# A change to a kernel

A Trainium2 kernel in raw Bass. Each change is traced through the code before it is run; then its result is given, and at the end why.

## The inputs

The reference program's inputs, by name, type and shape:

~~~text
L0_attn_x: float32 [8, 1024, 128]
L0_attn_qkv_w: float32 [128, 384]
L0_attn_qkv_b: float32 [384]
L0_attn_gate_w: float32 [128, 128]
L0_attn_gate_b: float32 [128]
L0_attn_ln_g: float32 [128]
L0_attn_ln_b: float32 [128]
L0_ffn_router_w: float32 [8, 128]
L0_ffn_router_b: float32 [8]
L0_ffn_temperature: float32 [1]
L0_ffn_wg: float32 [8, 128, 256]
L0_ffn_wp: float32 [8, 128, 256]
L0_ffn_wo: float32 [8, 256, 128]
~~~

## The kernel

This version passes the check below. Parts that the changes do not touch are left out, as marked.

~~~python
from contextlib import ExitStack
import concourse.bass as bass
from concourse import mybir
F32 = mybir.dt.float32
F32R = mybir.dt.float32r
BF16 = mybir.dt.bfloat16
I32 = mybir.dt.int32
U32 = mybir.dt.uint32
ALU = mybir.AluOpType
ACT = mybir.ActivationFunctionType
AX_X = mybir.AxisListType.X
LN_EPS = 1e-5
# ... lines 13 to 17 left out
def sparse_block_kernel(nc, x, qkv_w, qkv_b, gate_w, gate_b, ln_g, ln_b,
                        router_w, router_b, temperature, wg, wp, wo, out):
    P = nc.NUM_PARTITIONS
    B, T, D = x.shape
    E, _, FF = wg.shape
    C = T // P
    NT = B * C
    G = 4
    GW = G * P
    NG = NT // G
    GB = C // G
    D1 = D + 1
    FB = FF // P
    NTOK = NT * P
    K = E - 1
    K2 = 2 * K
    W = 2 * P
    NBLOCK = NT // 2 + K - 1
    PAIRS = (NT - K + 1) // 2
    SINGLES = NT + K - 1 - 2 * PAIRS
# ... lines 38 to 43 stand in the diff
    GATE_UP, TOKEN, GATE_LOW, SLOT_UP = range(2 * D, 2 * D + 4)
    ROW_UP, ROW = 2 * D + 2, 2 * D + 4
    NOWHERE = 2 * NBLOCK * W
    LV, V1 = E + D1, slice(E, E + D1)
    HIGH, LOW, DOWN = slice(0, 2 * FF), slice(2 * FF, 4 * FF), slice(4 * FF, 4 * FF + FB * D)
    W_EXPERT = DOWN.stop
    assert D == P and C == 8 and GB == 2 and FB == 2 and K * NT <= 512
    x_view = x.rearrange("b (c p) d -> b p c d", p=P)
# ... lines 52 to 61 stand in the diff
        return sum(width(m) == 2 for m in range(n))
    def gone_after(n):
        return 16 * sum(width(m) for m in range(n % NB, n + 1, NB))
    with ExitStack() as ctx:
        def sb(name, shape, dt=F32):
            return ctx.enter_context(nc.sbuf_tensor(name, shape, dt))
        def sem(name):
            return ctx.enter_context(nc.semaphore(name))
        def steps(names):
            return [sem(name) for name in names.split()]
        rows = sb("rows", [P, NT, ROW])
        with ExitStack() as late:
            def last_use(name, shape, dt=F32):
                return late.enter_context(nc.sbuf_tensor(name, shape, dt))
# ... lines 76 to 87 stand in the diff
        ident = sb("ident", [P, P])
        ones = sb("ones", [P, P])
        causal = sb("causal", [P, P])
        minus = sb("minus", [P, P])
        blank = sb("blank", [P, ROW])
# ... lines 93 to 142 left out
        top1, top2, rank1, rank2, is_low, first_low, second_low, gate_scale = (
            score[:].rearrange("p t e -> p (t e)")[:, a * NT:(a + 1) * NT] for a in range(8))
        class_no = sb("class_no", [P, K])
# ... lines 146 to 157 stand in the diff
        single_from = sb("single_from", [1, 2, K + 1])
        pair_end = sb("pair_end", [1, K])
        pair_len = sb("pair_len", [1, K - 1])
        row_tile = sb("row_tile", [1, 2, NE], I32)
        before_class = sb("before_class", [K2, K2])
        ones_h = sb("ones_h", [P, P], BF16)
        tile_h = sb("tile_h", [K2, P], BF16)
        before_h = sb("before_h", [P, P], BF16)
        cls = sb("cls", [P, 2, NT])
        member = sb("member", [P, 2, K, NT], BF16)
        placed = sb("placed", [P, 2, NT, K])
        tile_sum = sb("tile_sum", [NT, K2], BF16)
        class_sum = sb("class_sum", [K2, 1], I32)
        class_tiles = sb("class_tiles", [K2, 1], I32)
# ... lines 172 to 176 left out
        in_later = on_placed[:, 0:2 * NE * (K - 1)].rearrange("o (a n k) -> o a n k", a=2, k=K - 1)
        single_later = on_placed[:, 500:500 + 2 * SINGLES * (K + 1)].rearrange("o (a n k) -> o a n k", a=2, k=K + 1)
        single_part = on_placed[:, 700:700 + 2 * SINGLES * (K - 1)].rearrange("o (a n k) -> o a n k", a=2, k=K - 1)
        pair_part = rB[0:1].rearrange("o t e -> o (t e)")[:, 0:2 * NE * (K - 1)]\
            .rearrange("o (a n k) -> o a n k", a=2, k=K - 1)
        assert 500 >= 2 * NE * (K - 1) and 700 >= 500 + 2 * SINGLES * (K + 1) and 2 * K * NT >= 700 + 2 * SINGLES * (K - 1)
        spare = rA[0:1].rearrange("o t e -> o (t e)")
        entry_cls = spare[:, 0:2 * NPACK * PACK].rearrange("o (a n) -> o a n", a=2)
        shifted = spare[:, 2 * NPACK * PACK:4 * NPACK * PACK].rearrange("o (r k) -> o r k", k=PACK)
        pair_sum_s = spare[:, 200:200 + 2 * NE].rearrange("o (a n) -> o a n", a=2)
        tile_f = spare[:, 300:300 + 2 * NE].rearrange("o (a n) -> o a n", a=2)
        single_cls, single_tile, change = (
            spare[:, at:at + 2 * SINGLES].rearrange("o (a n) -> o a n", a=2) for at in (400, 430, 460))
        assert 4 * NPACK * PACK <= 200 and 2 * NE <= 100 and 2 * SINGLES <= 30
        powers = sb("powers", [1, PACK])
# ... lines 192 to 197 stand in the diff
                return early.enter_context(nc.sbuf_tensor(name, shape, dt))
            th = first("th", [P, GW])
# ... lines 200 to 205 left out
            ktok = first("ktok", [P, G, P])
            scores = first("scores", [P, 2, G, P])
# ... lines 208 to 219 stand in the diff
            "stat_step var_ready sqrt_out scale_ready z_act z_dve z_pool zT_ready zT_act zT_dve base_done")
        lv_ready = [sem(f"lv_ready{g}") for g in range(NG)]
        (v_biased, w_lv_ready, lv_act, lv_dve) = steps("v_biased w_lv_ready lv_act lv_dve")
        ew_loaded = [sem(f"ew_loaded{e}") for e in range(E)]
        (route_dve, route_act, route_pe) = steps("route_dve route_act route_pe")
        (projections_rounded, projections_divided, z_rounded, z_divided) = steps(
            "projections_rounded projections_divided z_rounded z_divided")
        (g_ready, k_ready, q_ready, th_done, kg_done, ek_done, eq_done, kp_done, qp_done) = steps(
            "g_ready k_ready q_ready th_done kg_done ek_done eq_done kp_done qp_done")
        (a_ready, a_masked, kt_ready, kt_saved, s_ready, s_saved, o_ready, den_step, row_done,
         o_half, half_step, o_chunk, chunk_step) = steps(
            "a_ready a_masked kt_ready kt_saved s_ready s_saved o_ready den_step row_done "
            "o_half half_step o_chunk chunk_step")
        (whole_loaded, w_rounded, w_divided, class_counted, pack_ready, gate_step, gates_summed, gates_inverted) = steps(
            "whole_loaded w_rounded w_divided class_counted pack_ready gate_step gates_summed gates_inverted")
        row_in = [sem(f"row_in{q}") for q in range(NB)]
        row_out = [sem(f"row_out{q}") for q in range(NB)]
# ... lines 237 to 255 left out
        turn_bank = {g: 4 + at for at, line in enumerate(TURN_BANKS) for g in line}
        lv_bank = {g: 2 * at for at, line in enumerate(LV_BANKS) for g in line}
        turned_before = {g: line[i] for line in TURN_BANKS for i, g in enumerate(line[1:])}
        lv_before = {g: line[i] for line in LV_BANKS for i, g in enumerate(line[1:])}
        assert all(sorted(sum(lines, ())) == list(range(NG)) for lines in (
# ... lines 261 to 263 left out
        def col_summed(s):
            return COL_SHIFTED + ROUND * s + 1
        RANKED_STEP = col_summed(SINKHORN_ITERS - 1) + 14
# ... lines 267 to 280 stand in the diff
        def z_high(n):
            return group(n % 2, z_split)
# ... lines 283 to 290 left out
        PE_WIDE = PE_SLOTS + 1
        def states_before(n):
# ... lines 293 to 303 stand in the diff
            for b in range(B):
                sp.dma_start(rows[:, b * C:(b + 1) * C, BASE], x_view[b]).then_inc(x_in[b], 16)
            def load_expert(e):
                sp.dma_start(w_expert[:, e, LOW][:, 0:FF], wg[e]).then_inc(ew_loaded[e], 16)
                sp.dma_start(w_expert[:, e, LOW][:, FF:2 * FF], wp[e]).then_inc(ew_loaded[e], 16)
                sp.dma_start(w_expert[:, e, DOWN].rearrange("p (b d) -> p b d", b=FB),
                             wo[e].rearrange("(b p) d -> p b d", p=P)).then_inc(ew_loaded[e], 16)
            load_expert(0)
            sp.wait_ge(const_ready, NCONST)
            sp.dma_start(by_lower.rearrange("(n p) r -> p n r", p=P),
                         blank[:].unsqueeze(1).to_broadcast([P, 2 * (NBLOCK + 1), ROW])).then_inc(lower_cleared, 16)
            sp.dma_start(by_upper.rearrange("(n p) r -> p n r", p=P),
                         blank[:, 0:ROW_UP].unsqueeze(1).to_broadcast([P, 2 * (NBLOCK + 1), ROW_UP])).then_inc(upper_cleared, 16)
            def load_row(n, source, columns):
# ... lines 318 to 328 stand in the diff
                    sp.wait_ge(landed, NE)
                sp.dma_start(row[:, q, 0:tiles, 0:columns],
                             source.rearrange("(t p) r -> p t r", p=P)[:, bass.ds(first, tiles), :]).then_inc(row_in[q], 16)
# ... lines 332 to 344 stand in the diff
        @block.gpsimd
        def _(pool):
            pool.memset(ones[:], 1.0).then_inc(const_ready, 1)
            pool.memset(ident[:], 0.0).then_inc(const_ready, 1)
            pool.memset(minus[:], -1.0 / P).then_inc(const_ready, 1)
            pool.memset(minus_one[:], -1.0).then_inc(const_ready, 1)
            pool.memset(causal[:], 1.0).then_inc(const_ready, 1)
            pool.memset(ones_h[:], 1.0).then_inc(const_ready, 1)
            pool.memset(tile_h[:], float(W)).then_inc(const_ready, 1)
            pool.memset(before_h[:], 1.0).then_inc(const_ready, 1)
            pool.memset(before_class[:], 1.0).then_inc(const_ready, 1)
            def count_up(target, pattern, base, per_partition=0):
                return pool.iota(target, pattern=pattern, base=base, channel_multiplier=per_partition,
                                 allow_small_or_imprecise_dtypes=True).then_inc(const_ready, 1)
# ... lines 359 to 361 left out
            pool.memset(blank[:], 0.0).then_inc(const_ready, 1)
            pool.memset(lv[:, :, LV - 1], 1.0).then_inc(const_ready, 1)
            pool.wait_ge(const_ready, NCONST - 7)
            pool.affine_select(out=ident[:], in_=ident[:], compare_op=ALU.not_equal, fill=1.0, base=0,
                               pattern=[[-1, P]], channel_multiplier=1).then_inc(const_ready, 1)
            pool.affine_select(out=causal[:], in_=causal[:], compare_op=ALU.is_ge, fill=0.0, base=0,
                               pattern=[[1, P]], channel_multiplier=-1).then_inc(const_ready, 1)
            pool.affine_select(out=before_h[:], in_=before_h[:], compare_op=ALU.is_ge, fill=0.0, base=-1,
                               pattern=[[1, P]], channel_multiplier=-1).then_inc(const_ready, 1)
            pool.affine_select(out=before_class[:], in_=before_class[:], compare_op=ALU.is_ge, fill=0.0, base=-1,
                               pattern=[[1, K2]], channel_multiplier=-1).then_inc(const_ready, 1)
            count_up(blank[:, TOKEN:TOKEN + 1].bitcast(U32), [[1, 1]], NOWHERE)
            count_up(blank[:, SLOT_UP:SLOT_UP + 1].bitcast(U32), [[1, 1]], NOWHERE)
            pool.wait_ge(const_ready, NCONST - 1)
            pool.memset(before_class[0:K, K:K2], 0.0).then_inc(const_ready, 1)
            pool.wait_ge(v_loaded, 16 * 4)
            pool.wait_ge(const_ready, NCONST)
# ... lines 379 to 391 left out
            pool.wait_ge(w_loaded, 16 * 4)
# ... lines 393 to 408 left out
            for k in range(PACK):
                pool.memset(powers[:, k:k + 1], float(E ** k)).then_inc(pack_ready, 1)
# ... lines 411 to 417 left out
            pool.memset(before_wide[:], 1.0).then_inc(pack_ready, 1)
            pool.wait_ge(pack_ready, PACK + 5)
            for a in range(2):
                pool.affine_select(out=before_wide[:, a], in_=before_wide[:, a], compare_op=ALU.is_ge, fill=0.0,
                                   base=a * K - 1, pattern=[[1, K + 1]], channel_multiplier=-1).then_inc(pack_ready, 1)
            pool.wait_ge(pack_ready, PACK + 7)
            pool.memset(before_wide[0:K, 1], 0.0).then_inc(pack_ready, 1)
# ... lines 425 to 438 left out
            pool.wait_ge(route_dve, RANKED_STEP)
# ... lines 440 to 447 left out
            pool.tensor_tensor(top2, top2, second_low, ALU.subtract)
            gate(pool.tensor_tensor(top1, top1, first_low, ALU.subtract))
# ... lines 450 to 454 left out
            pool.tensor_tensor(rows[:, :, GATE_LOW], first_low, gate_scale, ALU.mult)
            gate(pool.tensor_tensor(rows[:, :, GATE_UP], second_low, gate_scale, ALU.mult))
            pool.wait_ge(lower_cleared, 16)
            pool.wait_ge(route_dve, SLOTS_STEP)
            for n in range(NG):
# ... lines 460 to 466 stand in the diff
                for k in range(width(n)):
                    pool.wait_ge(y_saved, tiles_before(n) + k + 1)
                    pool.indirect_dma_start(by_upper, bass.IndirectOffsetOnAxis(
                        ap=row[:, q, k, SLOT_UP:SLOT_UP + 1].bitcast(U32), axis=0),
                        row[:, q, k, 0:ROW_UP], None, bounds_check=NBLOCK * W - 1, oob_is_err=False)\
                        .then_inc(row_out[q], 16)
                if n >= AHEAD:
                    pool.wait_ge(row_out[(n - AHEAD) % NB], gone_after(n - AHEAD))
                    pool.sem_inc(landed, 1)
            for n in range(NE - AHEAD, NE):
                pool.wait_ge(row_out[n % NB], gone_after(n))
# ... lines 478 to 486 left out
            for n in range(2 * NE - NB, 2 * NE):
                pool.wait_ge(row_out[n % NB], gone_after(n))
        @block.scalar
        def _(act):
# ... lines 491 to 493 left out
            act.dma_start(g_col[:], ln_g.rearrange("(p a) -> p a", a=1)).then_inc(v_loaded, 16)
            act.dma_start(b_col[:], ln_b.rearrange("(p a) -> p a", a=1)).then_inc(v_loaded, 16)
            act.dma_start(w_raw[:, WV], qkv_w[:, 2 * D:3 * D]).then_inc(v_loaded, 16)
            act.dma_start(bias_row[:, WV], qkv_b[2 * D:3 * D].partition_broadcast(P)).then_inc(v_loaded, 16)
# ... lines 498 to 505 left out
            act.wait_ge(const_ready, NCONST)
# ... lines 507 to 519 left out
            act.dma_start(w_raw[:, 0:2 * D], qkv_w[:, 0:2 * D]).then_inc(w_loaded, 16)
            act.dma_start(w_raw[:, WG], gate_w).then_inc(w_loaded, 16)
            normalise(0)
            act.dma_start(bias_row[:, 0:2 * D], qkv_b[0:2 * D].partition_broadcast(P)).then_inc(w_loaded, 16)
            act.dma_start(bias_row[:, WG], gate_b.partition_broadcast(P)).then_inc(w_loaded, 16)
# ... lines 525 to 566 left out
            def exp_query(n):
                act.wait_ge(q_ready, n + 1)
# ... lines 569 to 592 left out
            def round_expert(e):
                act.wait_ge(ew_loaded[e], 48)
                act.activation(w_split[:, e, HIGH], w_expert[:, e, LOW], ACT.Copy).then_inc(w_rounded, 1)
            def round_z(n):
                act.wait_ge(q_ready, n - 1)
                act.activation(z_high(n), group(n), ACT.Copy).then_inc(z_rounded, 1)
            tanh_gate(0)
            act.wait_ge(route_dve, SHIFTED)
# ... lines 601 to 604 left out
            act.wait_ge(route_dve, COL_SHIFTED)
# ... lines 606 to 634 left out
            for n in range(EARLY, NG):
# ... lines 636 to 639 left out
                if SPLIT <= n + 2 < NG:
# ... lines 641 to 647 left out
                save_state(n, 2)
                if ahead:
                    relu_key(n + 1)
# ... lines 651 to 657 stand in the diff
                if width(n) == 1:
                    act.activation(w_plain[:, n % 2, 0:2 * FF], w_whole[:, bass.ds(number, 1), :].rearrange("p a f -> p (a f)"),
                                   ACT.Copy).then_inc(w_copied, 1)
                else:
                    act.activation(w_now[:, n % 2, :], w_split[:, bass.ds(number, 1), 0:4 * FF].rearrange("p a f -> p (a f)"),
                                   ACT.Copy).then_inc(w_copied, 1)
            def round_xT(n):
# ... lines 665 to 669 left out
                act.activation(xT_high[:, n % 2], psum[:, 6 + n % 2, 0:W], ACT.Copy).then_inc(xT_rounded, 1)
            def save_relu(n):
                if n >= 2:
                    act.wait_ge(h_done, n - 1)
                if width(n) == 1:
                    act.wait_ge(u_up, n + 1)
                    act.activation(relu[:, n % 2, 0:FF], psum[:, 2 * (n % 2), 0:FF], ACT.Relu).then_inc(relu_done, 1)
# ... lines 677 to 706 stand in the diff
                        act.wait_ge(w_divided, E)
                        copy_weights(n + 4, expert(1, i + 4 - NE))
        @block.vector
        def _(dve):
            def chain_on(signal):
                count = [0]
                def step(ins):
                    count[0] += 1
                    ins.then_inc(signal, 1)
                def link(ins):
                    step(ins)
                    dve.wait_ge(signal, count[0])
                return count, step, link
# ... lines 720 to 774 left out
            chain, step, link = chain_on(route_dve)
# ... lines 776 to 799 left out
            def divide_projections():
                dve.wait_ge(projections_rounded, 1)
                dve.tensor_tensor(w_low[:, REST], w_in[:, REST], w_high[:, REST].bitcast(F32), ALU.subtract).then_inc(projections_divided, 1)
            def divide_z(n):
                dve.wait_ge(z_rounded, n - SPLIT + 1)
                dve.tensor_tensor(z_low(n), group(n), z_high(n).bitcast(F32), ALU.subtract).then_inc(z_divided, 1)
            def mask(n):
                dve.wait_ge(a_ready, n + 1)
                dve.tensor_tensor(scores[:, n % 2], psum[:, 4, :].rearrange("p (g t) -> p g t", g=G),
                                  causal[:].unsqueeze(1).to_broadcast([P, G, P]), ALU.mult).then_inc(a_masked, 1)
            def finish(n):
# ... lines 811 to 818 left out
                for t in range(G):
                    acc = rows[:, n * G + t, BASE]
                    dve.scalar_tensor_tensor(acc, o[:, t // 2, t % 2, 0:D], rden[:, t:t + 1], acc,
                                             ALU.mult, ALU.add).then_inc(row_done, 1)
            def finish_half(n, half):
# ... lines 824 to 830 left out
                dve.tensor_scalar(den[:, ks].unsqueeze(2), o[:, :, D:D1], DEN_EPS, None, ALU.add).then_inc(half_step, 1)
# ... lines 832 to 835 left out
                for k in range(2):
                    t = 2 * half + k
                    acc = rows[:, n * G + t, BASE]
                    dve.scalar_tensor_tensor(acc, o[:, k, 0:D], rden[:, t:t + 1], acc, ALU.mult, ALU.add)\
                       .then_inc(row_done, 1)
            def finish_last(c):
                dve.wait_ge(o_chunk, c + 1)
# ... lines 843 to 847 left out
                dve.wait_ge(base_done, NG)
                acc = rows[:, (NG - 1) * G + c, BASE]
                dve.scalar_tensor_tensor(acc, o[:, 0:D], rden[:, c:c + 1], acc, ALU.mult, ALU.add)\
                   .then_inc(row_done, 1)
# ... lines 852 to 890 left out
            def top(shares, vmax, vrank):
# ... lines 892 to 903 left out
            def members():
# ... lines 905 to 908 left out
                step(dve.tensor_scalar(cls[:, 0, :], v64[:], -1.0, float(E), ALU.mult, ALU.add))
                link(dve.tensor_scalar(cls[:, 1, :], u64[:], -1.0, float(E - 1), ALU.mult, ALU.add))
                link(dve.tensor_tensor(member[:], cls[:].unsqueeze(2).to_broadcast([P, 2, K, NT]),
                                       class_no[:].unsqueeze(1).unsqueeze(3).to_broadcast([P, 2, K, NT]),
                                       ALU.is_equal))
                assert chain[0] == MEMBER_STEP, chain[0] - MEMBER_STEP
            def tile_sums():
                dve.wait_ge(route_pe, PE_COUNTS)
                link(dve.tensor_copy(tile_sum[:], psum[0:NT, ROUTE_BANK, COUNT]))
                assert chain[0] == TILE_SUM_STEP
            def class_bounds():
                dve.wait_ge(route_pe, PE_CLASSES)
                link(dve.tensor_scalar(class_sum[:], psum[0:K2, ROUTE_BANK, COUNT][:, 0:1], float(W - 1), None, ALU.add))
                link(dve.tensor_scalar(class_tiles[:], class_sum[:], W.bit_length() - 1, None, ALU.arith_shift_right))
                dve.tensor_copy(class_tilesf[:], class_tiles[:]).then_inc(class_counted, 1)
# ... lines 924 to 929 stand in the diff
            def slots():
                dve.wait_ge(route_pe, PE_SLOTS)
                for a, bank in PLACES:
                    link(dve.tensor_tensor(placed[:, a].rearrange("p t k -> p k t"),
                                           psum[:, bank, 0:K * NT].rearrange("p (k t) -> p k t", k=K),
                                           member[:, a], ALU.mult))
                assert chain[0] == PLACED_STEP, chain[0] - PLACED_STEP
                link(dve.tensor_reduce(slot[:], placed[:], AX_X, ALU.add))
                step(dve.tensor_copy(slot_u[:], slot[:, 0, :]))
                link(dve.tensor_copy(rows[:, :, SLOT_UP].bitcast(U32), slot[:, 1, :]))
                assert chain[0] == SLOTS_STEP, chain[0] - SLOTS_STEP
# ... lines 941 to 1015 left out
            def pair_bounds():
                link(dve.tensor_scalar(pair_sum[:], class_sum[:], -float(P), None, ALU.add))
                link(dve.tensor_scalar(pair_no[:], pair_sum[:], W.bit_length() - 1, None, ALU.arith_shift_right))
                link(dve.tensor_copy(pairs_f[:], pair_no[:]))
# ... lines 1020 to 1025 stand in the diff
                dve.wait_ge(o_ready, EARLY + 1)
                dve.wait_ge(route_pe, PE_WIDE)
                link(dve.tensor_copy(bounds[:].rearrange("o w a k -> o (w a k)"), psum[0:1, 7, WIDE]))
            pairs_to, singles_to = bounds[:, 0], bounds[:, 1]
            entry_pairs, entry_singles = slice(0, PAIRS), slice(PAIRS, NE)
            def over_entries(values, count):
                return values.unsqueeze(2).to_broadcast([1, 2, count, values.shape[2]])
            def over_classes(values, classes):
                return values.unsqueeze(1).unsqueeze(3).to_broadcast([1, 2, values.shape[1], classes])
            def class_lengths():
                step(dve.tensor_tensor(len_s[:], singles_to[:, :, 1:], singles_to[:, :, 0:K], ALU.subtract))
                link(dve.tensor_tensor(blocks_before[:], pairs_to, singles_to, ALU.add))
                step(dve.tensor_tensor(len_b[:], blocks_before[:, :, 1:], blocks_before[:, :, 0:K], ALU.subtract))
# ... lines 1039 to 1044 left out
            def pair_places():
# ... lines 1046 to 1051 left out
            def single_places():
# ... lines 1053 to 1057 left out
                link(dve.tensor_reduce(single_tile, single_part, AX_X, ALU.add))
                link(dve.tensor_tensor(single_tile, single_tile, len_b[:, :, 0:1].to_broadcast([1, 2, SINGLES]), ALU.add))
                step(dve.tensor_scalar(single_tile, single_tile, -1.0, 2.0, ALU.add, ALU.mult))
                link(dve.tensor_tensor(single_cls, single_cls, entry_cls[:, :, entry_singles], ALU.subtract))
                step(dve.tensor_tensor(change, single_cls, single_later[:, :, :, 0], ALU.mult))
                link(dve.tensor_tensor(single_tile, single_tile, tile_f[:, :, entry_singles], ALU.subtract))
            def choose_singles():
                step(dve.tensor_tensor(entry_cls[:, :, entry_singles], entry_cls[:, :, entry_singles], change, ALU.add))
                link(dve.tensor_tensor(single_tile, single_tile, single_later[:, :, :, 0], ALU.mult))
                link(dve.tensor_tensor(tile_f[:, :, entry_singles], tile_f[:, :, entry_singles], single_tile, ALU.add))
                link(dve.scalar_tensor_tensor(change, tile_f[:, :, entry_singles], -2.0 * NBLOCK, single_later[:, :, :, K],
                                              ALU.add, ALU.mult))
# ... lines 1070 to 1075 stand in the diff
                link(dve.tensor_reduce(packed[:], shifted, AX_X, ALU.add))
                step(dve.tensor_copy(packed_no[:], packed[:]))
# ... lines 1078 to 1090 stand in the diff
                else:
                    finish_half(n - 1, 0)
                    if n == EARLY + 1:
# ... lines 1094 to 1099 left out
                if n + 1 < NG:
                    gate_key(n + 1)
                    if SPLIT <= n + 2 < NG:
                        divide_z(n + 2)
                    query(n + 1)
                if n - 1 in SPLIT_AFTER:
                    divide_expert(SPLIT_AFTER[n - 1])
                if n in TABLES:
# ... lines 1108 to 1116 stand in the diff
                    if n >= 2:
                        dve.wait_ge(u_up, n - 1)
                    dve.tensor_copy(xT_plain[:, n % 2, 0:P], psum[:, 6 + n % 2, 0:P]).then_inc(xT_ready, 1)
                    return
                dve.wait_ge(xT_rounded, pairs_before(n) + 1)
                dve.tensor_tensor(xT_low[:, n % 2], psum[:, 6 + n % 2, 0:W], xT_high[:, n % 2].bitcast(F32),
                                  ALU.subtract).then_inc(xT_ready, 1)
            def product(n):
# ... lines 1125 to 1133 left out
                dve.tensor_tensor(hT[:, n % 3].rearrange("p f t -> p (f t)"), relu[:, n % 2],
                                  psum[:, 2 * (n % 2) + 1, :], ALU.mult).then_inc(h_done, 1)
            def save_y(n):
                dve.wait_ge(wo_done, n + 1)
                by = (GATE_LOW, GATE_UP)[n // NE]
                for k in range(width(n)):
                    target = row[:, n % NB, k, BASE]
                    dve.scalar_tensor_tensor(target, psum[:, 4 + n % 2, k * D:(k + 1) * D],
                                             row[:, n % NB, k, by:by + 1], target, ALU.mult, ALU.add)\
                       .then_inc(y_saved, 1)
            for a in range(2):
                n0 = a * NE
                rest_xT(n0)
# ... lines 1147 to 1153 stand in the diff
                    if 0 <= i + 1 < NE:
                        save_y(n + 1)
                    if i + 4 < NE:
                        rest_xT(n + 4)
        @block.tensor
        def _(pe):
            pe.wait_ge(rw_loaded, 16 * 3)
            pe.wait_ge(const_ready, NCONST)
# ... lines 1162 to 1236 left out
            def project(n, what):
# ... lines 1238 to 1257 left out
                if what == "q":
                    if n <= EARLY:
                        pe.wait_ge(kg_done, n + 1)
                    elif n == EARLY + 1:
                        pe.wait_ge(route_dve, PLACED_STEP)
                    else:
                        pe.wait_ge(qp_done, n)
                    product(psum[:, bank_q(n), :], WQ).then_inc(q_ready, 1)
            def out_chunk(n, c):
                b, cb = n // GB, G * (n % GB) + c
                if c == 0:
                    pe.wait_ge(a_masked, n + 1)
                    if n > 0:
                        pe.wait_ge(row_done, n * G)
# ... lines 1272 to 1279 left out
                if n == NG - 1:
                    last.then_inc(o_chunk, 1)
# ... lines 1282 to 1294 left out
            def route_maxima():
                pe.wait_ge(route_dve, TOKEN_MAX)
                pe.transpose(psum[0:NT, ROUTE_BANK, 0:P], v64[:], ident[:]).then_inc(route_pe, 1)
            def route_spread():
                pe.wait_ge(route_dve, DIAG)
                pe.matmul(psum[:, ROUTE_BANK, 0:NT], ones[0:NT, :], diag[:], start=True, stop=True)\
                  .then_inc(route_pe, 1)
            def route_sums(s):
                pe.wait_ge(route_dve, col_summed(s))
                target = psum[:, ROUTE_BANK, 0:NT].rearrange("p (b e) -> p b e", e=E)
# ... lines 1305 to 1308 left out
            def route_counts():
                pe.wait_ge(route_dve, MEMBER_STEP)
                for a in range(2):
                    for k in range(K):
                        at = COUNT.start + a * K + k
                        last = pe.matmul(psum[0:NT, ROUTE_BANK, at:at + 1], member[:, a, k, :], ones_h[:, 0:1],
                                         start=True, stop=True)
# ... lines 1316 to 1321 stand in the diff
                pe.wait_ge(route_dve, CLASS_STEP)
                pe.wait_ge(a_masked, EARLY)
                for a, bank in PLACES:
                    place = psum[:, bank, 0:K * NT]
                    pe.matmul(place, before_h[:], member[:, a].rearrange("p k t -> p (k t)"), start=True, stop=False)
                    for k in range(K):
                        pe.matmul(place[:, k * NT:(k + 1) * NT],
                                  tile_sum[:, a * K + k:a * K + k + 1].to_broadcast([NT, P]), before_h[0:NT, 0:NT],
                                  start=False, stop=False)
                    last = pe.matmul(place.rearrange("p (k t) -> p k t", t=NT), tile_h[:],
                                     class_before[:, a * K:(a + 1) * K].unsqueeze(2).to_broadcast([K2, K, NT]),
                                     start=False, stop=True)
                last.then_inc(route_pe, 1)
            def route_wide():
                pe.wait_ge(route_dve, WIDE_STEP)
                pe.matmul(psum[:, 7, WIDE], ones_h[0:K2, :], wide[:].rearrange("q w a k -> q (w a k)"),
                          start=True, stop=True).then_inc(route_pe, 1)
            def score(n):
                pe.wait_ge(kp_done, n + 1)
                pe.wait_ge(qp_done, n + 1)
                if n == EARLY:
                    pe.wait_ge(route_dve, PLACED_STEP)
# ... lines 1344 to 1401 left out
            for n in range(EARLY, NG):
# ... lines 1403 to 1419 left out
                add_state(n, 3)
                if n == EARLY:
# ... lines 1422 to 1438 stand in the diff
            def up(n):
                pe.wait_ge(w_copied, n + 1)
# ... lines 1441 to 1446 stand in the diff
                            at = half * FF + f * P
                            last = pe.matmul(psum[:, 2 * (n % 2), at:at + P], w_plain[:, n % 2, at:at + P],
# ... lines 1449 to 1451 left out
                x_high, x_low = xT_high[:, n % 2, :], xT_low[:, n % 2, :]
                for half, signal in enumerate((g_up, u_up)):
                    for f in range(FB):
                        at = half * FF + f * P
                        high, low = w_now[:, n % 2, at:at + P], w_now[:, n % 2, 2 * FF + at:2 * FF + at + P]
                        target = psum[:, 2 * (n % 2) + half, f * W:(f + 1) * W]
# ... lines 1458 to 1460 left out
                    last.then_inc(signal, 1)
            def down(n, number):
# ... lines 1463 to 1468 stand in the diff
                        weights = w_down[:, bass.ds(number, 1), f * D:(f + 1) * D].rearrange("p a d -> p (a d)")
                        last = pe.matmul(psum[:, 4 + n % 2, k * D:(k + 1) * D], hT[:, n % 3, f, k * P:(k + 1) * P],
                                         weights, start=(f == 0), stop=(f == FB - 1))
                last.then_inc(wo_done, 1)
# ... lines 1473 to 1482 stand in the diff
                    pe.wait_ge(ew_loaded[E - 1], 48)
                turn_row(n0)
                turn_row(n0 + 1)
                for i in range(-2, NE - 1):
# ... lines 1487 to 1489 left out
                    if 0 <= i + 1 < NE:
                        down(n + 1, expert(a, i + 1))
# ... lines 1492 to 1511 left out
~~~

## The check

Each version is built for the chip and then run in the instruction-level simulator with its race detector on. The run must end, and the outputs must be finite and agree with the reference within bounds. A version can fail by a data race, a semaphore race, a deadlock, NaN or inf, wrong values, a read of memory that it has not written, or a refusal by the build. The simulator fills memory that was never written with NaN and refuses most reads of bytes that still belong to an earlier tile.

## Change 1, to the kernel above

~~~diff
--- before.py
+++ after.py
@@ -38,6 +38,8 @@
     NE = PAIRS + SINGLES
     NB = 10
     AHEAD = 2
+    LEAD = 6
+    SOON = 52
     PACK = 8
     NPACK = -(-NE // PACK)
     BASE, Z = slice(0, D), slice(D, 2 * D)
@@ -52,10 +54,11 @@
     out_rows = out.rearrange("b t d -> (b t) d")
     by_lower = nc.dram_tensor("by_lower", ((NBLOCK + 1) * W, ROW), F32).ap()
     by_upper = nc.dram_tensor("by_upper", ((NBLOCK + 1) * W, ROW_UP), F32).ap()
+    FIRST_PASS = [*range(LEAD), *range(PAIRS, NE), *range(LEAD, PAIRS)]
+    def listed(n):
+        return FIRST_PASS[n] if n < NE else n - NE
     def width(n):
-        return 1 + ((n % NE >= SINGLES) if n < NE else (n % NE < PAIRS))
-    def listed(n):
-        return (n + PAIRS) % NE if n < NE else n - NE
+        return 1 + (listed(n) < PAIRS)
     def tiles_before(n):
         return sum(width(m) for m in range(n))
     def pairs_before(n):
@@ -76,12 +79,10 @@
             with nc.sbuf_tensor("w_plain", [P, 2, 4 * FF], F32) as w_plain:
                 pass
             w_now = last_use("w_now", [P, 2, 4 * FF], F32R)
-            w_whole = last_use("w_whole", [P, E, 2 * FF])
+            row = last_use("row", [P, NB, 2, ROW])
             with nc.sbuf_tensor("xT_plain", [P, 2, W], F32) as xT_plain:
                 pass
             xT_high = last_use("xT_high", [P, 2, W], F32R)
-            xT_low = last_use("xT_low", [P, 2, W], F32R)
-            relu = last_use("relu", [P, 2, FB * W])
         with nc.sbuf_tensor("z_split", [P, NT, P], F32R) as z_split:
             pass
         zT = sb("zT", [P, NT, P])
@@ -146,12 +147,22 @@
         pair_at = sb("pair_at", [1, NE])
         tile_at = sb("tile_at", [1, NE])
         before_wide = sb("before_wide", [K2, 2, K + 1])
-        wide = sb("wide", [K2, 2, 2, K + 1], BF16)
+        wide = sb("wide", [K2, 3, 2, K + 1], BF16)
+        soon_sum = sb("soon_sum", [K2, 1], I32)
+        soon_no = sb("soon_no", [K2, 1], I32)
+        soon_f = sb("soon_f", [K2, 1])
+        soon_len = sb("soon_len", [1, K])
+        soon_end = sb("soon_end", [1, K])
+        soon_more = sb("soon_more", [1, K - 1])
+        lead_part = sb("lead_part", [1, LEAD, K - 1])
+        lead_sum = sb("lead_sum", [1, LEAD])
+        lead_late = sb("lead_late", [1, LEAD])
+        lead_need = sb("lead_need", [1, LEAD], I32)
         pair_sum = sb("pair_sum", [K2, 1], I32)
         pair_no = sb("pair_no", [K2, 1], I32)
         pairs_f = sb("pairs_f", [K2, 1])
         single_f = sb("single_f", [K2, 1])
-        bounds = sb("bounds", [1, 2, 2, K + 1])
+        bounds = sb("bounds", [1, 3, 2, K + 1])
         len_s = sb("len_s", [1, 2, K])
         blocks_before = sb("blocks_before", [1, 2, K + 1])
         len_b = sb("len_b", [1, 2, K])
@@ -192,6 +203,7 @@
         packed = sb("packed", [1, 2 * NPACK])
         packed_no = sb("packed_no", [1, 2 * NPACK], I32)
         need = sb("need", [1, PAIRS])
+        need_first = sb("need_first", [1, PAIRS])
         need_no = sb("need_no", [1, PAIRS], I32)
         with ExitStack() as early:
             def first(name, shape, dt=F32):
@@ -208,12 +220,14 @@
             state = first("state", [P, C, D1])
             den = first("den", [P, G])
             rden = first("rden", [P, G])
-        row = sb("row", [P, NB, 2, ROW])
+        xT_low = sb("xT_low", [P, 2, W], F32R)
+        relu = sb("relu", [P, 2, FB * W])
         hT = sb("hT", [P, 3, FB, W])
+        w_whole = sb("w_whole", [P, E, 2 * FF])
         psum = ctx.enter_context(nc.psum_tensor("psum", [P, 8, 512], F32))
         x_in = [sem(f"x_in{b}") for b in range(B)]
-        (v_loaded, w_loaded, const_ready, lower_cleared, upper_cleared, scattered) = steps(
-            "v_loaded w_loaded const_ready lower_cleared upper_cleared scattered")
+        (v_loaded, w_loaded, const_ready, lower_cleared, upper_cleared, scattered_soon, scattered_late) = steps(
+            "v_loaded w_loaded const_ready lower_cleared upper_cleared scattered_soon scattered_late")
         (rw_loaded, rw_pe, rw_step, w_scaled, w_summed, w_sum_saved, w_step) = steps(
             "rw_loaded rw_pe rw_step w_scaled w_summed w_sum_saved w_step")
         (stat_step, var_ready, sqrt_out, scale_ready, z_act, z_dve, z_pool, zT_ready, zT_act, zT_dve, base_done) = steps(
@@ -267,14 +281,15 @@
         MEMBER_STEP = RANKED_STEP + 4
         TILE_SUM_STEP = MEMBER_STEP + 1
         CLASS_STEP = TILE_SUM_STEP + 3
-        PLACED_STEP = CLASS_STEP + 2
+        PLACED_STEP = CLASS_STEP + 3
         SLOTS_STEP = PLACED_STEP + 3
-        WIDE_STEP = SLOTS_STEP + 6
-        TABLES_STEP = WIDE_STEP + 35
+        WIDE_STEP = SLOTS_STEP + 9
+        TABLES_STEP = WIDE_STEP + 43
         ROUTE_BANK = 2
         COUNT = slice(K * NT, K * NT + K2)
-        WIDE = slice(480, 480 + 4 * (K + 1))
-        LAST_BANKS = (6, 7, 0, 1)
+        SOON_COUNT = slice(K * NT + K2, K * NT + K2 + 1)
+        WIDE = slice(464, 464 + 6 * (K + 1))
+        LAST_BANKS = (6, 7, 3, 4)
         PLACES = [(0, ROUTE_BANK), (1, 4)]
         def group(n, of=zT):
             return of[:, n * G:(n + 1) * G, :].rearrange("p g t -> p (g t)")
@@ -293,11 +308,17 @@
             return (C - 1) * (n // GB) + G * (n % GB)
         def turn_of(n):
             return n // NB + 1
-        def load_numbers(engine, ap, top):
-            _, numbers = nc.values_load_multi_w_load_instructions(
-                ap, engines=[engine], min_val=0, max_val=top, bass_reorder=False,
-                skip_runtime_bounds_check_because="eight class numbers below 8 in base 8")
-            return numbers
+        def pack_reader(engine):
+            packs = {}
+            def expert(a, i):
+                at = listed(a * NE + i)
+                k = a * NPACK + at // PACK
+                if k not in packs:
+                    _, (packs[k],) = nc.values_load_multi_w_load_instructions(
+                        packed_no[:, k:k + 1], engines=[engine], min_val=0, max_val=E ** PACK - 1, bass_reorder=False,
+                        skip_runtime_bounds_check_because="eight class numbers below 8 in base 8")
+                return (packs[k] >> (3 * (at % PACK))) & (E - 1)
+            return expert
         block = ctx.enter_context(nc.Block())
         @block.sync
         def _(sp):
@@ -318,11 +339,14 @@
                 q, tiles = n % NB, width(n)
                 if n >= NB:
                     sp.wait_ge(row_out[q], gone_after(n - NB))
-                if n == 1:
-                    return
                 first = sp.value_load(row_tile[:, n // NE, listed(n):listed(n) + 1], min_val=0, max_val=2 * NBLOCK)
                 if n == 0:
-                    sp.wait_ge(scattered, 16 * NT)
+                    sp.wait_ge(q_ready, NG - 1)
+                    sp.wait_ge(scattered_soon, 16 * SOON)
+                if n < LEAD:
+                    sp.wait_ge(scattered_late, sp.value_load(lead_need[:, n:n + 1], min_val=1, max_val=16 * (NT - SOON)))
+                if n == LEAD:
+                    sp.wait_ge(scattered_late, 16 * (NT - SOON))
                 if NE <= n < NE + PAIRS:
                     sp.wait_ge(landed, sp.value_load(need_no[:, n - NE:n - NE + 1], min_val=1, max_val=NE))
                 if n == NE + PAIRS:
@@ -332,13 +356,15 @@
             for e in range(1, E - 1):
                 sp.wait_ge(o_ready, FREED_BY[e] + 1)
                 load_expert(e)
-            sp.wait_ge(q_ready, NG)
+            sp.wait_ge(route_dve, TABLES_STEP)
+            for n in range(LEAD):
+                load_row(n, by_lower, ROW)
+            sp.wait_ge(o_chunk, G)
             sp.dma_start(w_whole[:, :, 0:FF], wg.rearrange("e p f -> p e f")).then_inc(whole_loaded, 16)
             sp.dma_start(w_whole[:, :, FF:2 * FF], wp.rearrange("e p f -> p e f")).then_inc(whole_loaded, 16)
-            sp.wait_ge(o_chunk, G)
-            load_expert(E - 1)
-            sp.wait_ge(route_dve, TABLES_STEP)
-            for n in range(NE):
+            for n in range(LEAD, NE):
+                if n == LEAD + 4:
+                    load_expert(E - 1)
                 load_row(n, by_lower, ROW)
             for n in range(NE, 2 * NE):
                 load_row(n, by_upper, ROW_UP)
@@ -460,7 +486,8 @@
                 for t in range(n * G, (n + 1) * G):
                     pool.wait_ge(row_done, t + 1)
                     pool.indirect_dma_start(by_lower, bass.IndirectOffsetOnAxis(ap=slot_u[:, t:t + 1], axis=0),
-                                            rows[:, t, :], None).then_inc(scattered, 16)
+                                            rows[:, t, :], None)\
+                        .then_inc(scattered_soon if t < SOON else scattered_late, 16)
             pool.wait_ge(upper_cleared, 16)
             for n in range(NE):
                 q = n % NB
@@ -651,7 +678,10 @@
                 save_state(n, 3)
                 if n in SPLIT_AFTER:
                     round_expert(SPLIT_AFTER[n])
-            round_expert(E - 2)
+                if n == NG - 2:
+                    round_expert(E - 2)
+            act.wait_ge(route_dve, TABLES_STEP)
+            expert = pack_reader(mybir.EngineType.Activation)
             def copy_weights(n, number):
                 if n >= 2:
                     act.wait_ge(u_up, n - 1)
@@ -677,30 +707,24 @@
                 else:
                     act.wait_ge(g_up, n + 1)
                     act.activation(relu[:, n % 2], psum[:, 2 * (n % 2), :], ACT.Relu).then_inc(relu_done, 1)
-            act.wait_ge(whole_loaded, 32)
-            act.wait_ge(route_dve, TABLES_STEP)
-            packs = load_numbers(mybir.EngineType.Activation, packed_no[:], E ** PACK - 1)
-            def expert(a, i):
-                at = listed(a * NE + i)
-                return (packs[a * NPACK + at // PACK] >> (3 * (at % PACK))) & (E - 1)
-            second = act.value_load(row_tile[:, 0, listed(1):listed(1) + 1], min_val=0, max_val=2 * NBLOCK)
-            act.wait_ge(w_divided, E - 1)
-            copy_weights(0, expert(0, 0))
-            copy_weights(1, expert(0, 1))
-            act.wait_ge(scattered, 16 * NT)
-            act.dma_start(row[:, 1, 0, :], by_lower.rearrange("(t p) r -> p t r", p=P)[:, bass.ds(second, 1), :]
-                          .rearrange("p t r -> p (t r)")).then_inc(row_in[1], 16)
             for a in range(2):
                 n0 = a * NE
+                if a == 0:
+                    act.wait_ge(w_divided, E - 1)
+                    copy_weights(0, expert(0, 0))
                 round_xT(n0)
+                if a == 0:
+                    copy_weights(1, expert(0, 1))
                 round_xT(n0 + 1)
                 for i in range(-2, NE - 1):
                     n = n0 + i
-                    if a == 0 and i == 6:
+                    if a == 0 and i == LEAD + 14:
                         round_expert(E - 1)
                     if i + 2 < NE:
                         save_relu(n + 2)
                     if i + 4 < NE:
+                        if n + 4 == LEAD:
+                            act.wait_ge(whole_loaded, 32)
                         copy_weights(n + 4, expert(a, i + 4))
                         round_xT(n + 4)
                     elif a == 0 and i + 4 < NE + 2:
@@ -924,6 +948,7 @@
                 dve.wait_ge(class_counted, 1)
                 link(dve.tensor_scalar(class_before[:], before_class[:], class_tilesf[:], None, ALU.mult))
                 assert chain[0] == CLASS_STEP, chain[0] - CLASS_STEP
+                step(dve.tensor_copy(soon_sum[:], psum[0:K2, ROUTE_BANK, SOON_COUNT]))
             def invert_gates():
                 dve.wait_ge(gates_summed, 1)
                 dve.reciprocal(gate_scale, gate_scale).then_inc(gates_inverted, 1)
@@ -1020,6 +1045,9 @@
                 link(dve.tensor_tensor(single_f[:], class_tilesf[:], pairs_f[:], ALU.subtract))
                 dve.wait_ge(pack_ready, PACK + 8)
                 step(dve.tensor_scalar(wide[:, 0], before_wide[:], pairs_f[:], None, ALU.mult))
+                link(dve.tensor_scalar(soon_no[:], soon_sum[:], W.bit_length() - 1, None, ALU.arith_shift_right))
+                link(dve.tensor_copy(soon_f[:], soon_no[:]))
+                step(dve.tensor_scalar(wide[:, 2], before_wide[:], soon_f[:], None, ALU.mult))
                 link(dve.tensor_scalar(wide[:, 1], before_wide[:], single_f[:], None, ALU.mult))
                 assert chain[0] == WIDE_STEP, chain[0] - WIDE_STEP
             def save_bounds():
@@ -1070,6 +1098,17 @@
                 link(dve.tensor_tensor(tile_f[:, :, entry_singles], tile_f[:, :, entry_singles], change, ALU.subtract))
                 step(dve.tensor_copy(row_tile[:], tile_f))
                 link(dve.tensor_scalar(entry_cls[:, 1, 0:NE], entry_cls[:, 1, 0:NE], 1.0, None, ALU.add))
+            def lead_waits():
+                soon_to = bounds[:, 2, 0]
+                link(dve.tensor_tensor(soon_len[:], soon_to[:, 1:], soon_to[:, 0:K], ALU.subtract))
+                link(dve.tensor_tensor(soon_end[:], pairs_to[:, 0, 0:K], soon_len[:], ALU.add))
+                link(dve.tensor_tensor(soon_more[:], soon_end[:, 1:], soon_end[:, 0:K - 1], ALU.subtract))
+                link(dve.tensor_tensor(lead_part[:], in_later[:, 0, 0:LEAD], soon_more[:].unsqueeze(1)
+                                       .to_broadcast([1, LEAD, K - 1]), ALU.mult))
+                link(dve.tensor_reduce(lead_sum[:], lead_part[:], AX_X, ALU.add))
+                link(dve.scalar_tensor_tensor(lead_late[:], lead_sum[:], soon_end[:, 0:1], pair_at[:, 0:LEAD],
+                                              ALU.add, ALU.is_le))
+                link(dve.tensor_scalar(lead_need[:], lead_late[:], float(16 * (NT - SOON) - 1), 1.0, ALU.mult, ALU.add))
             def entry_numbers():
                 link(dve.tensor_tensor(shifted, entry_cls.rearrange("o a (r k) -> o (a r) k", k=PACK),
                                        powers[:].unsqueeze(1).to_broadcast([1, 2 * NPACK, PACK]), ALU.mult))
@@ -1078,13 +1117,14 @@
                 link(dve.tensor_tensor(pair_part[:, 0, entry_pairs], in_later[:, 1, entry_pairs],
                                        pair_len[:].unsqueeze(1).to_broadcast([1, PAIRS, K - 1]), ALU.mult))
                 link(dve.tensor_reduce(need[:], pair_part[:, 0, entry_pairs], AX_X, ALU.add))
-                link(dve.tensor_scalar(need_no[:], need[:], pair_end[:, 0:1], float(SINGLES), ALU.add, ALU.add))
+                link(dve.tensor_scalar(need_first[:], need[:], pair_end[:, 0:1], float(LEAD), ALU.add, ALU.max))
+                link(dve.tensor_scalar(need_no[:], need_first[:], float(SINGLES), None, ALU.add))
                 assert chain[0] == TABLES_STEP, chain[0] - TABLES_STEP
             def divide_expert(e):
                 dve.wait_ge(w_rounded, e + 1)
                 dve.tensor_tensor(w_split[:, e, LOW], w_expert[:, e, LOW], w_split[:, e, HIGH].bitcast(F32), ALU.subtract)\
                    .then_inc(w_divided, 1)
-            TABLES = {5: class_lengths, 6: pair_places, 8: single_places, 9: choose_singles, 11: entry_numbers}
+            TABLES = {5: class_lengths, 6: pair_places, 8: single_places, 9: choose_singles, 10: lead_waits, 11: entry_numbers}
             for n in range(EARLY, NG):
                 if n == EARLY:
                     finish(n - 1)
@@ -1108,9 +1148,9 @@
                     TABLES[n]()
                 if n + 1 < NG:
                     key(n + 1)
+            divide_expert(E - 2)
             for c in range(G):
                 finish_last(c)
-            divide_expert(E - 2)
             def rest_xT(n):
                 if width(n) == 1:
                     dve.wait_ge(row_turned, n + 1)
@@ -1147,7 +1187,7 @@
                 rest_xT(n0 + 1)
                 for i in range(-2, NE - 1):
                     n = n0 + i
-                    if a == 0 and i == 7:
+                    if a == 0 and i == LEAD + 15:
                         divide_expert(E - 1)
                     if i + 2 < NE:
                         product(n + 2)
@@ -1316,6 +1356,8 @@
                 last.then_inc(route_pe, 1)
             def route_totals():
                 pe.wait_ge(route_dve, TILE_SUM_STEP)
+                pe.matmul(psum[0:K2, ROUTE_BANK, SOON_COUNT], tile_sum[:], before_h[0:NT, SOON:SOON + 1],
+                          start=True, stop=True)
                 pe.matmul(psum[0:K2, ROUTE_BANK, COUNT][:, 0:1], tile_sum[:], ones_h[0:NT, 0:1], start=True, stop=True)\
                   .then_inc(route_pe, 1)
             def route_places():
@@ -1422,17 +1464,12 @@
                     route_wide()
                 out_chunk(n, 2)
                 out_chunk(n, 3)
-            def unread(count):
-                for _ in range(count):
-                    pe.matmul(psum[:, 3, 0:K * NT], before_h[:], member[:, 0].rearrange("p k t -> p (k t)"),
-                              start=True, stop=True)
-            unread(36)
-            pe.wait_ge(scattered, 16 * NT)
-            unread(13)
             def turn_row(n):
                 pe.wait_ge(row_in[n % NB], 16 * turn_of(n))
                 if n >= 2:
                     pe.wait_ge(xT_ready, n - 1)
+                else:
+                    pe.wait_ge(row_done, NT - G + n + 1)
                 for k in range(width(n)):
                     last = pe.transpose(psum[:, 6 + n % 2, k * P:(k + 1) * P], row[:, n % NB, k, Z], ident[:])
                 last.then_inc(row_turned, 1)
@@ -1441,6 +1478,8 @@
                 pe.wait_ge(xT_ready, n + 1)
                 if n >= 2:
                     pe.wait_ge(h_done, n - 1)
+                if n == 1:
+                    pe.wait_ge(row_done, NT - 1)
                 if width(n) == 1:
                     for half, signal in enumerate((g_up, u_up)):
                         for f in range(FB):
@@ -1463,6 +1502,8 @@
                 pe.wait_ge(h_done, n + 1)
                 if n >= 2:
                     pe.wait_ge(y_saved, tiles_before(n - 1))
+                if n == 0:
+                    pe.wait_ge(row_done, NT)
                 w_down = w_expert[:, :, DOWN]
                 for k in range(width(n)):
                     for f in range(FB):
@@ -1473,10 +1514,7 @@
             for e in range(E - 1):
                 pe.wait_ge(ew_loaded[e], 48)
             pe.wait_ge(route_dve, TABLES_STEP)
-            packs = load_numbers(mybir.EngineType.PE, packed_no[:], E ** PACK - 1)
-            def expert(a, i):
-                at = listed(a * NE + i)
-                return (packs[a * NPACK + at // PACK] >> (3 * (at % PACK))) & (E - 1)
+            expert = pack_reader(mybir.EngineType.PE)
             for a in range(2):
                 n0 = a * NE
                 if a == 1:
~~~

### Trace

1. Inventory, in diff order.
   - LEAD=6, SOON=52; FIRST_PASS, `listed` and `width` reorder the first pass.
   - `row` moves to the `late` stack; xT_low, relu and w_whole move behind `early`.
   - `wide`/`bounds` grow to 3; soon_* and lead_* tensors and need_first are new.
   - `scattered` splits in two. Step constants, SOON_COUNT, WIDE and LAST_BANKS change.
   - pack_reader loads numbers lazily.
   - SP loads six rows early, then w_whole, then expert E-1 inside the row loop.
   - Pool scatters increment by t. ACT moves round_expert(E-2) and drops its row DMA.
   - DVE gains the soon copy, lead_waits and need_first, and moves divide_expert.
   - PE gains a soon matmul and row_done waits, and loses the `unread` matmuls.

2. Sizes. Eight experts give K=7, K2=14. The input shape [8, 1024, 128] gives B=8 and C=8, so NT=64, NG=16. Then NBLOCK=38, PAIRS=29, SINGLES=12, NE=41, ROW=260. FIRST_PASS = 0..5, 29..40, 6..28, which is 6+12+23=41 entries, each once. Second-pass widths are unchanged.

3. Step counts. PLACED +3 holds the soon copy and two placed links. WIDE +9 is the old 6 plus soon_no, soon_f and wide[:,2]. TABLES +43 is 35 plus seven lead_waits links plus one extra need link. The assertions hold.

4. PSUM columns. COUNT is 448..462, SOON_COUNT 462..463, WIDE 464..512 with 3*2*8=48 values. All fit their banks. The soon matmul contracts 64 tiles with before_h[0:64,52], which is 1 for partitions below 52, so it sums exactly tiles 0..51. The total matmul after it has `start=True`; the Trainium skill's PSUM page says that clears bits, not data, so column 462 survives. One increment on the later matmul covers both.

5. Can the soon copy collide with route_places in bank 2? The copy is step CLASS_STEP+1, while PE waits for CLASS_STEP and then `pe.wait_ge(a_masked, EARLY)`. Column 462 is disjoint from 0..448, but the bank is the same. Order exists only if mask(EARLY-1) follows class_bounds on DVE. That order is in left-out lines. The separate a_masked wait would be redundant in the opposite order, which favours the safe one. This stays open.

6. Late region in bytes. w_now 8192, row 10*2*260*4=20800, xT_high 2048: 31040, inside zT's 32768. Slots 0..5 occupy 8192..20672, zT groups 4 to 10. SP waits for `q_ready` 15 before the first load, so projections through group 14 are finished. Slots 6 to 9 follow `o_chunk` G. xT_high lies in groups 14 and 15 and is written after row_turned, which follows every PE projection. w_now covers groups 0..3; ACT waits for w_divided 7, and divide_expert(6) comes after the DVE loop with query(15). w_plain and xT_plain still start with w_now and xT_high.

7. Early region. xT_low is 0..2048, exactly th; relu to 6144; hT to 12288; w_whole to 28672. DVE writes xT_low after finish_last. w_whole is loaded after `o_chunk` 4, while finish_last can still touch den and rden. Their offset is 2048+X+2048+4096+4128 = 12320+X, X being the left-out buffers. X of 16352 or more clears w_whole; a smaller X makes them overlap. Left-out lines decide. Double buffering of several 2048-byte inputs would reach that size.

8. Bank reuse at the end. Chunks use 6, 7, 3, 4. turn_row(0) waits for row_done 61 and turn_row(1) for 62, so banks 6 and 7 are read. up(1) writes 2 and 3 after row_done 63; down(0) writes 4 after 64. Each threshold matches its chunk. Earlier use of bank 3 is left out.

9. Are early rows complete? Slots are tile-major, so floor(soon/256) pairs of a class hold only tokens of tiles below 52. soon_end[c]=pairs before c plus that number; in_later telescopes the differences. `is_le` against pair_at marks the late ones, if pair_at is zero-based (left out). Need is 1 or 192. The other case waits for all twelve late scatters. From n=6 on, 192 is demanded. Disjoint rows of by_lower may be in flight together, as with by_upper and `landed`.

10. Is a wait of 1 on scattered_late ambiguous? Tiles 52, 53 and later can be in flight together, and any could supply the first increment. The DMA page warns that an intermediate value does not name what landed. No data depends on value 1: those rows come from scattered_soon at 832, its full total. The ambiguity has no data consequence, but a strict semaphore check could object.

11. Second-pass need: max(r,6)+12. For r<=6, eighteen entries cover the six leads and all singles. For r=7 it is 19, where pair 6 stands; for r=29 it is 41=NE. Exact.

12. Cycles. SP's six loads need scatters, row_done and TABLES_STEP, none of which needs a row. PE reaches turn_row(0) after the out chunks. whole_loaded is awaited at i=2, before copy_weights(6), the first single; SP issues it after o_chunk. Expert 7 is loaded before row 10, rounded at i=20, divided at i=21; row 10 needs only row_out of entry 0. round_expert(6) in ACT iteration 14 needs o_ready from its FREED_BY entry; PE's group 14 does not need ACT's group 15. No cycle shows. Row slot 1 is now loaded by SP with the same row_in[1] count.

13. Weighing. The printed arithmetic, thresholds and aliases agree. The riskiest new access is the lead load into zT groups 4 to 10, closed by `sp.wait_ge(q_ready, NG - 1)` for space and `scattered_soon` 832 for data. Residual risks are the threshold of 1, the soon copy in bank 2 and den against w_whole; none is certain from printed lines. The forecast is a pass, with moderate confidence.

Verdict before the run: it passes the check (chance of passing: 60 in 100).

### Result

The version failed with a data race.

~~~text
PsumBankConflict: PSUM bank conflict (core 0): PE WRITE(psum) and the earlier DVE READ(psum) both use PSUM bank 2, partitions 0-31, and nothing orders them: the earlier instruction is DVE instruction #204 and engine PE is only synchronized with DVE instructions through #203.
Prior Instruction I-5065 : DVE TensorCopy wait:S[route_dve]>=53 out=[dt.int32@soon_sum_set:[[1, 14], [1, 1]]] in=[dt.float32@psum_set+1486:[[4096, 14], [1, 1]]]  update:S[route_dve]++1
Current Instruction I-6717 :  PE Matmult wait:S[a_masked]>=3 out=[dt.float32@psum_set+1024:[[4096, 128], [1, 448]]] in=[dt.bfloat16@member_set:[[896, 128], [1, 448]], dt.bfloat16@before_h_set:[[128, 128], [1, 128]]] start_tensor_calc=True stop_tensor_calc=False tile_size=(128, 128) tile_position=(0, 0) 
~~~

## Trying a fix

Step 5 found it: DVE #204 waits for `route_dve` 53 and reads offset 1486, column 462 of bank 2; the matmul writes columns 0 to 447. `a_masked` 3 orders only through #203. PE has to wait for `CLASS_STEP + 1`, the copy's own increment.

~~~diff
--- before.py
+++ after.py
@@ -1362,5 +1362,5 @@
                   .then_inc(route_pe, 1)
             def route_places():
-                pe.wait_ge(route_dve, CLASS_STEP)
+                pe.wait_ge(route_dve, CLASS_STEP + 1)
                 pe.wait_ge(a_masked, EARLY)
                 for a, bank in PLACES:
~~~

The copy's completion raises `route_dve` to `CLASS_STEP + 1`, and the next step, the first placed product, waits for PE_SLOTS, so the new threshold names exactly the copy and adds no cycle. No count changes. The fault may have hidden another: SP's wait of 1 on `scattered_late` while several late scatters can raise it together, with no order between them. That and the untested memory overlaps keep the chance moderate. Chance of passing: 50 in 100.

The patched version failed with a semaphore race.

~~~text
SemaphoreRace: SP (I-10630) waits for semaphore $114 scattered_late >= 1, which can be met by Pool (I-2079) (incremented it to 16) and also by Pool (I-2091) (incremented it to 64): on hardware the wait may pass after either.
~~~

### A second try, on top of the first

The first try's cause was right and its fault is gone; it hid another, the one step 10 left open. SP's `value_load(lead_need...)` can give 1, and twelve scatters raise `scattered_late` by 16 each. The first brings it to 16, which meets the wait, and I-2091 is the fourth, at 64. Pool starts tiles 52 and later after `row_done` alone. So a later increment follows neither the wait nor the completion of the one counted, and either may meet the wait. The lead line and the `lead_need` scale of `float(16 * (NT - SOON) - 1)` bring it. A repair needs ordered levels, as `landed` has: Pool raises `late_level` once before the scatters and once after waiting for all 192, and SP waits for 1 or 2.

~~~diff
--- before.py
+++ after.py
@@ -227,6 +227,6 @@
         psum = ctx.enter_context(nc.psum_tensor("psum", [P, 8, 512], F32))
         x_in = [sem(f"x_in{b}") for b in range(B)]
-        (v_loaded, w_loaded, const_ready, lower_cleared, upper_cleared, scattered_soon, scattered_late) = steps(
-            "v_loaded w_loaded const_ready lower_cleared upper_cleared scattered_soon scattered_late")
+        (v_loaded, w_loaded, const_ready, lower_cleared, upper_cleared, scattered_soon, scattered_late, late_level) = steps(
+            "v_loaded w_loaded const_ready lower_cleared upper_cleared scattered_soon scattered_late late_level")
         (rw_loaded, rw_pe, rw_step, w_scaled, w_summed, w_sum_saved, w_step) = steps(
             "rw_loaded rw_pe rw_step w_scaled w_summed w_sum_saved w_step")
@@ -345,5 +345,5 @@
                     sp.wait_ge(scattered_soon, 16 * SOON)
                 if n < LEAD:
-                    sp.wait_ge(scattered_late, sp.value_load(lead_need[:, n:n + 1], min_val=1, max_val=16 * (NT - SOON)))
+                    sp.wait_ge(late_level, sp.value_load(lead_need[:, n:n + 1], min_val=1, max_val=2))
                 if n == LEAD:
                     sp.wait_ge(scattered_late, 16 * (NT - SOON))
@@ -483,4 +483,5 @@
             pool.wait_ge(lower_cleared, 16)
             pool.wait_ge(route_dve, SLOTS_STEP)
+            pool.sem_inc(late_level, 1)
             for n in range(NG):
                 for t in range(n * G, (n + 1) * G):
@@ -489,4 +490,6 @@
                                             rows[:, t, :], None)\
                         .then_inc(scattered_soon if t < SOON else scattered_late, 16)
+            pool.wait_ge(scattered_late, 16 * (NT - SOON))
+            pool.sem_inc(late_level, 1)
             pool.wait_ge(upper_cleared, 16)
             for n in range(NE):
@@ -1109,5 +1112,5 @@
                 link(dve.scalar_tensor_tensor(lead_late[:], lead_sum[:], soon_end[:, 0:1], pair_at[:, 0:LEAD],
                                               ALU.add, ALU.is_le))
-                link(dve.tensor_scalar(lead_need[:], lead_late[:], float(16 * (NT - SOON) - 1), 1.0, ALU.mult, ALU.add))
+                link(dve.tensor_scalar(lead_need[:], lead_late[:], 1.0, None, ALU.add))
             def entry_numbers():
                 link(dve.tensor_tensor(shifted, entry_cls.rearrange("o a (r k) -> o (a r) k", k=PACK),
~~~

Both increments of `late_level` come from Pool in program order, so the second follows the one that a wait for 1 counts. Level 2 follows all 192, and `scattered_soon` 832 still guards the early rows. Pool's new wait depends on scatters that need no row, so no cycle appears, and DVE's step count is unchanged. One more semaphore is taken. Remaining risks are the left-out overlaps, chiefly `den` against `w_whole`, and wrong values that earlier failures hid. Chance of passing: 77 in 100.

The patched version passed the check.

The run confirms that `CLASS_STEP + 1` and `late_level` answer both messages; the patched version was not run on a chip. Against the first try, where "`a_masked` 3 orders only through #203", it is the `route_dve` wait for `CLASS_STEP` that reaches #203. "`row_done` alone" omits `lower_cleared` and `SLOTS_STEP`. Level 1 guards no data. Pool's `by_upper` scatters now wait for every late scatter, so that overlap is given up.

## Why change 1 failed

The Trainium skill's PSUM page gives the first rule: a TensorE write and a VectorE read in one bank and quadrant collide even on different columns. It measures wrong read data and status 1004 when they overlap. PE could be released while the copy was still reading, so a chip can be harmed. No run on a chip shows it. Before the change, no printed step between the `class_before` link and PE's placement read that bank.

The second fault has its own rule. An increment that a wait did not count is safe when it is ordered after the wait, or after the increments that the wait counted. The late scatters had neither order. In the kernel before the change, `scattered` was awaited at its full total, which leaves no increment uncounted. Here the early rows rested on `scattered_soon` and the late ones on the full total, so passing after either increment changed no data.

The trace in hindsight. Step 5 reached the exact pair and noted "The copy is step CLASS_STEP+1, while PE waits for CLASS_STEP", then leaned towards the safe order because the `a_masked` wait "would be redundant in the opposite order", though it left the point open. Either order of `mask` and `class_bounds` makes one of the two waits redundant, so this proves nothing. `PLACES = [(0, ROUTE_BANK), (1, 4)]` and `mask` reading bank 4 give that wait its own purpose.

Step 13 then dropped the finding to a residual risk, although nothing had closed it.

Step 10's doubt about a wait of 1 on `scattered_late` was borne out by the run of the first try, once the bank conflict no longer hid it. Its two halves both hold: the early rows do not depend on that value, and the check still objects. A known objection of the check called for a lower forecast than a moderate pass. The overlap of `den` and `w_whole` that step 7 left open raised no error in the run of the patched version.

To carry over. When a PSUM read is added just after a counted step, compare its own increment with the value that another engine awaits before it uses that bank in the same quadrant. Disjoint columns do not help, and an open order must not be closed by guessing why another wait exists. Where a wait asks for less than the full total of a semaphore, each increment it does not count that could help to meet it in place of a counted one must be ordered after the wait or after the increments it counts. The check asks for this even where no data rests on the wait.
